# A change to a kernel

A Trainium2 kernel in raw Bass. Each change is traced through the code before it is run; then its result is given, and at the end why.

## The inputs

From the reference program:

~~~python
kernel_name = 'mk_seq_preln_d1_jaxref_r4_16c52b'
_drawn_inputs = setup_inputs
def setup_inputs(seed: int=0):
    np.random.seed(seed)
    _w = jnp.asarray
    def _L0_attn_setup():
        import jax, jax.numpy as jnp
        import numpy as np
        B, N, D = (2, 512, 256)
        H, DH = (16, 64)
        SOFTCLAMP = 50.0
        SCALE = DH ** (-0.5)
        key = jax.random.key(seed)
        ks = jax.random.split(key, 5)
        std = D ** (-0.5)
        return {'x': jax.random.normal(ks[0], (B, N, D), dtype=jnp.float32), 'Wq': jax.random.normal(ks[1], (H * DH, D), dtype=jnp.float32) * std, 'Wk': jax.random.normal(ks[2], (H * DH, D), dtype=jnp.float32) * std, 'Wv': jax.random.normal(ks[3], (H * DH, D), dtype=jnp.float32) * std, 'Wo': jax.random.normal(ks[4], (D, H * DH), dtype=jnp.float32) * std}
    _L0_attn_in = _L0_attn_setup()
    def _L0_ffn_setup():
        import jax, jax.numpy as jnp
        import numpy as np
        D, FF, E, K = (256, 256, 8, 2)
        B, S = (4, 256)
        def _gelu(x):
            return jax.nn.gelu(x, approximate=False)
        key = jax.random.key(seed)
        ks = jax.random.split(key, 12)
        s = 0.02
        return {'x': jax.random.normal(ks[0], (B, S, D), jnp.float32), 'gate_w': jax.random.normal(ks[1], (D, E), jnp.float32) * s, 'gate_b': jnp.zeros((E,), jnp.float32), 'sw1': jax.random.normal(ks[2], (D, FF), jnp.float32) * s, 'sb1': jnp.zeros((FF,), jnp.float32), 'sw2': jax.random.normal(ks[3], (FF, D), jnp.float32) * s, 'sb2': jnp.zeros((D,), jnp.float32), 'w1': jax.random.normal(ks[4], (E, D, FF), jnp.float32) * s, 'b1': jnp.zeros((E, FF), jnp.float32), 'w2': jax.random.normal(ks[5], (E, FF, D), jnp.float32) * s, 'b2': jnp.zeros((E, D), jnp.float32)}
    _L0_ffn_in = _L0_ffn_setup()
    _d = {'L0_attn_x': _L0_attn_in['x'], 'L0_attn_Wq': _L0_attn_in['Wq'], 'L0_attn_Wk': _L0_attn_in['Wk'], 'L0_attn_Wv': _L0_attn_in['Wv'], 'L0_attn_Wo': _L0_attn_in['Wo'], 'L0_ffn_gate_w': _L0_ffn_in['gate_w'], 'L0_ffn_gate_b': _L0_ffn_in['gate_b'], 'L0_ffn_sw1': _L0_ffn_in['sw1'], 'L0_ffn_sb1': _L0_ffn_in['sb1'], 'L0_ffn_sw2': _L0_ffn_in['sw2'], 'L0_ffn_sb2': _L0_ffn_in['sb2'], 'L0_ffn_w1': _L0_ffn_in['w1'], 'L0_ffn_b1': _L0_ffn_in['b1'], 'L0_ffn_w2': _L0_ffn_in['w2'], 'L0_ffn_b2': _L0_ffn_in['b2']}
    _x0 = _d['L0_attn_x']
    _d['L0_attn_x'] = jax.random.normal(jax.random.fold_in(jax.random.key(seed), 1), (16, 512, 256), dtype=_x0.dtype)
    del _x0
    return _d
def setup_inputs(seed=0):
    import zlib
    import numpy as np
    out = dict(_drawn_inputs(seed))
    spreads = {'L0_ffn_gate_b': (0.0, 0.521),
     'L0_ffn_sb1': (0.0, 0.536),
     'L0_ffn_sb2': (0.0, 0.1),
     'L0_ffn_b1': (0.0, 0.8),
     'L0_ffn_b2': (0.0, 0.332)}
    factors = {'L0_ffn_w1': 4.301, 'L0_ffn_w2': 4.011}
    for name, (base, spread) in spreads.items():
        noise = np.random.default_rng([zlib.crc32(name.encode()), seed]).standard_normal(out[name].shape)
        drawn = base * np.exp(spread * noise) if base else spread * noise
        out[name] = jnp.asarray(drawn.astype(out[name].dtype))
    for name, factor in factors.items():
        out[name] = (out[name] * factor).astype(out[name].dtype)
    return out
~~~

## The kernel

This version passes the check below. Parts that the changes do not touch are left out, as marked.

~~~python
from contextlib import ExitStack
import concourse.bass as bass
from concourse import mybir
F32 = mybir.dt.float32
F32R = mybir.dt.float32r
I32 = mybir.dt.int32
ALU = mybir.AluOpType
ACT = mybir.ActivationFunctionType
AX = mybir.AxisListType
P = 128
D = 256
DC = D // P
NSEQ, N = 16, 512
NT = N // P
TOKENS = NSEQ * N
H, DH = 16, 64
PAIRS = H // 2
QUAD = 4
QD = P // QUAD
PROBS = 4
HD = H * DH
FF = 256
FC = FF // P
E = 8
K = 2
# ... lines 26 to 34 left out
IDLE_ROW = E * REGION
ROWS = IDLE_ROW + P
GOES_TO, WEIGHT = (D + 3, 0), (D + 2, 1)
TOKEN, BASE = 2, D + 4
FIRST, SECOND = slice(TOKEN, BASE + D), slice(0, TOKEN + D)
# ... lines 40 to 46 stand in the diff
        return [("scores", i, p, u) for u in UNIT_ORDER]
    units = [("turn1", 0, 0, 0), ("qk", 0, 0, 0)]
    for i in range(NSEQ):
        for p in range(PAIRS):
# ... lines 51 to 71 left out
AT = {unit: n for n, unit in enumerate(RING)}
EMPTIED_BY_ACT = ("scores", "v", "hidden")
EMPTIED = []
for unit in RING:
# ... lines 76 to 82 stand in the diff
    with ExitStack() as ctx:
        def sb(name, shape, dt=F32, stack=ctx):
            return stack.enter_context(nc.sbuf_tensor(name, shape, dt))
        def ps(name, shape):
            return ctx.enter_context(nc.psum_tensor(name, shape, F32))
        def sem(name):
            return ctx.enter_context(nc.semaphore(name))
# ... lines 90 to 92 left out
        with ExitStack() as arena:
            w_e1 = [sb(f"w_e1{s}", [P, DC, E * FF], F32R, arena) for s in ("h", "l")]
            w_e2 = [sb(f"w_e2{s}", [P, FC, E * D], F32R, arena) for s in ("h", "l")]
# ... lines 96 to 110 left out
        w_1 = [w[:, GATE:].rearrange("p (c f) -> p c f", c=DC) for w in split["w_1"]]
        w_2 = [w[:, :].rearrange("p (c d) -> p c d", c=FC) for w in split["w_2"]]
        sb2_rows = sb("sb2_rows", [P, D], F32R)
        b1s = sb("b1s", [P, FC])
        gate_b = sb("gate_b", [E, 1])
# ... lines 116 to 122 stand in the diff
        tile_no = sb("tile_no", [P, 1])
        region = sb("region", [P, K, E])
        weights_at = sb("weights_at", [P, K, E])
        with ExitStack() as under:
            gelu = sb("gelu", [P, FC, N], F32, under)
        x2T = [sb(f"x2T{s}", [P, DC, N], F32R) for s in ("h", "l")]
        hT = [x2T[1], x2T[0]]
        row = sb("row", [P, NT, ROW])
        gateT = sb("gateT", [E, N])
# ... lines 132 to 139 stand in the diff
            for name in ("var_eps", "minus_half", "rstd", "newton"):
                ln[k][name] = sb(f"{name}{k}", [P, NT, 1])
        logit = sb("logit", [P, NT, E])
        norm1 = sb("norm1", [P, NT, 1])
# ... lines 144 to 147 left out
        chosen = sb("chosen", [P, K, NT, E], F32R)
        place = sb("place", [P, K, NT, E])
        taken = sb("taken", [P, K, NT + 1, E])
        totals_of = sb("totals_of", [P, K, NT, E])
# ... lines 152 to 157 stand in the diff
        mine = sb("mine", [P, K, E])
        found = sb("found", [P, 3, K, E])
        looked_up = sb("looked_up", [P, 3, K, 1])
        table_cols = sb("table_cols", [P, 2, K])
        table = sb("table", [2 * K, P], I32)
        pad_at = sb("pad_at", [P, K, E], I32)
        with ExitStack() as arena:
# ... lines 165 to 171 left out
            probs = [[sb(f"prob{k}{u}", [P, 2, UNIT_COLS[u]], F32, arena) for u in range(3)]
                     for k in reversed(range(PROBS))][::-1]
            key_sum = [sb(f"key_sum{k}", [P, 2, N - P], F32, arena) for k in range(2)]
            norm = sb("norm", [P, N], F32, arena)
            qT = sb("qT", [P, 2, N], F32R, arena)
# ... lines 177 to 187 stand in the diff
        acc = ps("acc", [P, 2, N])
        bank_o = ps("bank_o", [P, N])
        bank_d = ps("bank_d", [P, N])
        acc_tiles = acc[:, :, :].rearrange("p b (t d) -> p b t d", d=D)
# ... lines 192 to 212 left out
        zeroed = sem("zeroed")
# ... lines 214 to 228 left out
        e_hi = sem("e_hi")
        e_lo = sem("e_lo")
        bias_split = sem("bias_split")
        bias_placed = sem("bias_placed")
# ... lines 233 to 236 left out
        table_turned = sem("table_turned")
# ... lines 238 to 241 left out
        table_ready = sem("table_ready")
        padded = sem("padded")
        xin_loaded = [sem(f"xin_loaded{k}") for k in range(XIN)]
        base_loaded = [sem(f"base_loaded{k}") for k in range(XIN)]
        turned = sem("turned")
        in_hi = sem("in_hi")
# ... lines 248 to 254 stand in the diff
        y_ready = sem("y_ready")
        sent = [sem(f"sent{k}") for k in range(YOUT)]
        def rows(a):
            return a.rearrange("(c p) f -> p c f", p=P)
# ... lines 259 to 270 left out
        parts = [("w_k", 0), ("w_q", 1), ("w_o", 3), ("w_1", 5), ("w_2", 6)]
        x_tiles = x.rearrange("s (t p) d -> s p t d", p=P)
        out_rows = out.rearrange("s n d -> (s n) d")
# ... lines 274 to 279 stand in the diff
        @block.sync
        def _(sp):
            sp.dma_start(x_next[:, :, :], x_tiles[0]).then_inc(xnext_loaded, 16)
            for k, (dst, src) in enumerate(loads):
                sp.dma_start(dst, src).then_inc(loaded[k], 16)
                if k == 3:
# ... lines 286 to 291 stand in the diff
            sp.dma_start(base[IDLE_ROW:ROWS, :], pad[:, BASE:]).then_inc(idle_padded, 16)
# ... lines 293 to 303 stand in the diff
                    sp.dma_start(x_next[:, :, :], x_tiles[i + 1]).then_inc(xnext_loaded, 16)
                if i >= 1:
                    sp.wait_ge(residual_added, i)
                sp.dma_start(x_res[:, :, :], x_tiles[i]).then_inc(xres_loaded, 16)
            def load_experts(k, dst, src):
# ... lines 309 to 311 left out
            def rows_from(where, cells):
                return nc.values_load_multi_w_load_instructions(
                    where, engines=(mybir.EngineType.SP,), min_val=0, max_val=IDLE_ROW,
                    skip_runtime_bounds_check_because="counts of at most 8192 tokens in a region, or the idle block")[1]
            sp.wait_ge(ring_full, AT["qk", NSEQ - 1, PAIRS - 1, 0] + 1)
            load_experts(0, raw_e1, w1)
            sp.wait_ge(projected, NSEQ * PAIRS)
            load_experts(1, raw_e2, w2)
            sp.wait_ge(pad_known, 1)
            sp.wait_ge(pad_ready, 4)
            pad_rows = rows_from(pad_at[0:1, :, :].rearrange("p k e -> p (k e)"), K * E)
            for e in range(E):
                sp.dma_start(first[bass.ds(pad_rows[e], P), :], pad[:, FIRST]).then_inc(padded, 16)
            sp.wait_ge(first_sent, NSEQ * NT * 16)
            sp.wait_ge(padded, 16 * E)
            sp.wait_ge(idle_padded, 16 * 3)
            sp.wait_ge(table_ready, 1)
            def load_base(n):
                sp.dma_start(xin[n % XIN][:, BASE:],
                             base[bass.ds(tile_rows[n], P), :]).then_inc(base_loaded[n % XIN], 16)
            LAG = 2
            tile_rows = {}
            for n, (k, j) in enumerate(TILE):
                if j % BATCH == 0:
                    loaded_rows = rows_from(table[k:k + 1, j:j + BATCH], BATCH)
                    tile_rows.update({n + m: row for m, row in enumerate(loaded_rows) if j + m < TILES})
                if n == XIN:
                    for e in range(E):
                        row = pad_rows[E + e]
                        sp.dma_start(second[bass.ds(row, P), :], pad[:, SECOND]).then_inc(later_padded, 16)
                        sp.dma_start(base[bass.ds(row, P), :], pad[:, BASE:]).then_inc(later_padded, 16)
                if n == TILES:
                    sp.wait_ge(second_sent, NSEQ * NT * 16)
                    sp.wait_ge(later_padded, 16 * 2 * E)
                if n >= XIN:
                    sp.wait_ge(sent[(n - XIN) % YOUT], 16 * ((n - XIN) // YOUT + 1))
                at = xin[n % XIN]
                if k == 0:
                    sp.dma_start(at[:, FIRST], first[bass.ds(tile_rows[n], P), :]).then_inc(xin_loaded[n % XIN], 16)
                else:
                    sp.dma_start(at[:, SECOND],
                                 second[bass.ds(tile_rows[n], P), :]).then_inc(xin_loaded[n % XIN], 16)
                if n == TILES + LAG:
                    for m in range(YOUT):
                        sp.wait_ge(sent[m], 16 * len([t for t in range(TILES) if t % YOUT == m]))
# ... lines 357 to 360 left out
            for m in range(YOUT):
                sp.wait_ge(sent[m], 16 * len([t for t in range(len(TILE)) if t % YOUT == m]))
        @block.gpsimd
        def _(pool):
# ... lines 365 to 367 left out
            def clear_pad():
                nc.gpsimd.memset(pad[:, :], 0.0).then_inc(pad_ready, 1)
# ... lines 370 to 377 left out
            nc.gpsimd.memset(sb2_rows[:, :].bitcast(F32), 0.0).then_inc(const_ready, 1)
# ... lines 379 to 388 left out
            nc.gpsimd.iota(region[:, :, :], [[0, K], [REGION, E]], base=0, channel_multiplier=0,
                           allow_small_or_imprecise_dtypes=True)
            nc.gpsimd.iota(weights_at[:, :, :], [[0, K], [D, E]], base=0, channel_multiplier=0,
                           allow_small_or_imprecise_dtypes=True)
# ... lines 393 to 404 stand in the diff
                pool.wait_ge(x2n_ready, i + 1)
                pool.wait_ge(slot_steps, (i + 1) * SLOT_STEPS)
                for t in range(NT):
                    nc.gpsimd.indirect_dma_start(
                        out=second[:, :], out_offset=bass.IndirectOffsetOnAxis(ap=slot_ids[:, 1, t:t + 1], axis=0),
# ... lines 410 to 429 left out
            def sum_keys(i, p):
# ... lines 431 to 436 left out
                nc.gpsimd.tensor_tensor(sums[:, :, :], t0[:, :, P:N], t13[:, :, 0:N - P],
                                        ALU.add).then_inc(sum_steps, 1)
                pool.wait_ge(sum_steps, 3 * g + 1)
                nc.gpsimd.tensor_tensor(sums[:, :, P:], sums[:, :, P:], t2[:, :, :],
                                        ALU.add).then_inc(sum_steps, 1)
                pool.wait_ge(sum_steps, 3 * g + 2)
                nc.gpsimd.tensor_tensor(sums[:, :, 2 * P:], sums[:, :, 2 * P:],
                                        t13[:, :, N - P:], ALU.add).then_inc(sum_steps, 1)
# ... lines 445 to 447 left out
            nc.gpsimd.tensor_tensor(split["w_v"][1][:, :], raw["w_v"][:, :], split["w_v"][0][:, :].bitcast(F32),
                                    ALU.subtract).then_inc(v_split, 1)
# ... lines 450 to 467 left out
            for n, (k, j) in enumerate(TILE):
                pool.wait_ge(y_ready, n + 1)
                goes = xin[n % XIN][:, GOES_TO[k]:GOES_TO[k] + 1].bitcast(I32)
                if k == 0:
                    nc.gpsimd.indirect_dma_start(
                        out=base[:, :], out_offset=bass.IndirectOffsetOnAxis(ap=goes, axis=0),
                        in_=y_out[n % YOUT][:, :], in_offset=None, bounds_check=IDLE_ROW - 1,
                        oob_is_err=False).then_inc(sent[n % YOUT], 16)
                else:
                    nc.gpsimd.indirect_dma_start(
                        out=out_rows, out_offset=bass.IndirectOffsetOnAxis(ap=goes, axis=0),
                        in_=y_out[n % YOUT][:, :], in_offset=None, bounds_check=TOKENS - 1,
                        oob_is_err=False).then_inc(sent[n % YOUT], 16)
        @block.scalar
        def _(act):
            def split_hi(k):
# ... lines 484 to 487 left out
                nc.scalar.copy(split[name][0][:, :], raw[name][:, :]).then_inc(hi_split, 1)
# ... lines 489 to 492 left out
            def copy_xn_hi(i):
                slot = filled("turn1", i, 0, 0)
                nc.scalar.copy(xnT[0][:, :, :], slot[:, :, :]).then_inc(xn_hi, 1)
            def copy_v(i, t):
                slot = filled("v", i, t, 0)
                nc.scalar.copy(v[:, t, :], slot[:, :, :].rearrange("p a n -> p (a n)")).then_inc(act_emptied, 1)
# ... lines 499 to 523 left out
            def copy_x2_hi(i):
                slot = filled("turn2", i, 0, 0)
                nc.scalar.copy(x2T[0][:, :, :], slot[:, :, :]).then_inc(x2_hi, 1)
# ... lines 527 to 535 left out
            def split_experts(part):
                src = (raw_e1, raw_e2)[part]
                dst = (w_e1, w_e2)[part][0]
                act.wait_ge(experts_loaded[part], 16 * DC)
                for c in range(DC):
                    for half in (slice(0, E * FF // 2), slice(E * FF // 2, E * FF)):
                        nc.scalar.copy(dst[:, c, half], src[:, c, half]).then_inc(e_hi, 1)
# ... lines 543 to 579 left out
            split_experts(0)
            copy_x2_hi(NSEQ - 1)
            act.wait_ge(projected, NSEQ * PAIRS)
# ... lines 583 to 616 stand in the diff
                name, _ = parts[k]
                dve.wait_ge(hi_split, k + 1)
                nc.vector.tensor_tensor(split[name][1][:, :], raw[name][:, :],
                                        split[name][0][:, :].bitcast(F32), ALU.subtract).then_inc(lo_split, 1)
# ... lines 621 to 630 left out
            def layernorm_guess(which, i):
# ... lines 632 to 639 left out
                nc.vector.tensor_scalar(b["minus_half"][:, :, :], variance, EPS, -0.5, ALU.add,
                                        ALU.mult).then_inc(done, 1)
                dve.wait_ge(done, steps + 3)
                nc.vector.tensor_scalar(b["rstd"][:, :, :].bitcast(I32), b["var_eps"][:, :, :].bitcast(I32), -0.5,
                                        RSQRT_GUESS, ALU.mult, ALU.add).then_inc(done, 1)
            def layernorm_newton(which, i):
                b, steps, done = ln[which], i * LN_STEPS, ln_steps[which]
                rstd, newton = b["rstd"][:, :, :], b["newton"][:, :, :]
                for k in range(NEWTON):
                    dve.wait_ge(done, steps + (4 + 3 * k))
                    nc.vector.tensor_tensor(newton, rstd, rstd, ALU.mult).then_inc(done, 1)
                    dve.wait_ge(done, steps + (5 + 3 * k))
                    nc.vector.tensor_tensor(newton, newton, b["minus_half"][:, :, :], ALU.mult).then_inc(done, 1)
                    dve.wait_ge(done, steps + (6 + 3 * k))
                    nc.vector.scalar_tensor_tensor(rstd, newton, 1.5, rstd, ALU.add, ALU.mult).then_inc(done, 1)
# ... lines 655 to 661 left out
            def empty_turned1(i):
                slot = ring[AT["turn1", i, 0, 0] % 2]
                dve.wait_ge(xn_hi, i + 1)
                nc.vector.tensor_tensor(xnT[1][:, :, :], slot[:, :, :], xnT[0][:, :, :].bitcast(F32),
                                        ALU.subtract).then_inc(dve_emptied, 1)
            def empty_turned2(i):
                slot = ring[AT["turn2", i, 0, 0] % 2]
                dve.wait_ge(x2_hi, i + 1)
                nc.vector.tensor_tensor(x2T[1][:, :, :], slot[:, :, :], x2T[0][:, :, :].bitcast(F32),
                                        ALU.subtract).then_inc(dve_emptied, 1)
# ... lines 672 to 683 left out
            def weigh_values(i, c):
                g, quad = i * PAIRS + c, (i * PAIRS + c) // 2
                if c % 2 == 0:
# ... lines 687 to 689 left out
                    nc.vector.reciprocal(norm[:, :], bank_d[:, :]).then_inc(inverted, 1)
# ... lines 691 to 694 left out
                nc.vector.tensor_tensor(weighed[:, :], bank_o[:, :], norm[:, :], ALU.mult).then_inc(o_steps, 1)
            def split_values(i, c):
# ... lines 697 to 702 left out
                nc.vector.tensor_tensor(oT[1][:, :], weighed[:, :], oT[0][:, :].bitcast(F32),
                                        ALU.subtract).then_inc(o_steps, 1)
# ... lines 705 to 720 left out
            def empty_gate(i):
                n = AT["gate", i, 0, 0]
                dve.wait_ge(ring_full, n + 1)
                nc.vector.tensor_scalar(gateT[:, :], ring[n % 2][0:E, 0, :], gate_b[:, :], None,
                                        ALU.add).then_inc(dve_emptied, 1)
            def split_hidden(i):
# ... lines 727 to 729 left out
                nc.vector.tensor_tensor(hT[1][:, :, :], gelu[:, :, :], hT[0][:, :, :].bitcast(F32),
                                        ALU.subtract).then_inc(h_steps, 1)
            GATE_STEPS = 8
            def empty_logits(i):
# ... lines 734 to 738 left out
                nc.vector.tensor_tensor(logit[:, :, :], gates, norm1[:, :, :].to_broadcast([P, NT, E]),
                                        ALU.subtract).then_inc(dve_emptied, 1)
            def choose(i):
                step = [1]
                def then(ins):
                    step[0] += 1
                    ins.then_inc(gate_steps, 1)
                    dve.wait_ge(gate_steps, i * GATE_STEPS + step[0])
# ... lines 747 to 751 left out
                shape = [P, NT, E, E]
# ... lines 753 to 773 left out
            def place_tokens(i):
                step = [0]
                def then(ins):
                    step[0] += 1
                    ins.then_inc(slot_steps, 1)
                    dve.wait_ge(slot_steps, i * SLOT_STEPS + step[0])
# ... lines 780 to 814 left out
            for k in range(2):
                split_lo_part(k, slice(0, P)).then_inc(lo_first, 1)
            empty_turned1(0)
            empty_qk(0, 0)
            for k in range(2):
                split_lo_part(k, slice(P, HD)).then_inc(lo_split, 1)
            dve.wait_ge(small_loaded, 16 * 3)
            nc.vector.tensor_copy(bias_part[0][:, :], bias_raw[:, :]).then_inc(bias_split, 1)
            dve.wait_ge(bias_split, 1)
            nc.vector.tensor_tensor(bias_part[1][:, :], bias_raw[:, :], bias_part[0][:, :].bitcast(F32),
                                    ALU.subtract).then_inc(bias_split, 1)
# ... lines 826 to 900 left out
            def then(ins):
                step[0] += 1
                ins.then_inc(table_steps, 1)
                dve.wait_ge(table_steps, step[0])
            waiting = taken[:, :, 0, :]
            then(nc.vector.tensor_tensor(tiles_of[:, :, :], waiting, region[:, :, :], ALU.subtract))
            then(nc.vector.tensor_scalar(tiles_of[:, :, :], tiles_of[:, :, :], 1.0 / P,
                                         (P - 1.0) / P - 0.5 + 0.5 / P, ALU.mult, ALU.add))
# ... lines 909 to 916 stand in the diff
            then(nc.vector.tensor_scalar(found[:, 2, :, :], starts[:, :, :], tile_no[:, :], None, ALU.is_le))
            nc.vector.tensor_scalar(starts[:, :, :], starts[:, :, :], -float(P), -float(IDLE_ROW), ALU.mult,
                                    ALU.add)
            then(nc.vector.tensor_tensor(found[:, 2, :, :], found[:, 2, :, :], mine[:, :, :], ALU.subtract))
# ... lines 921 to 925 left out
            then(nc.vector.tensor_scalar(looked_up[:, 2, :, :], looked_up[:, 2, :, :], tile_no[:, :], float(P),
                                         ALU.mult, ALU.mult))
            then(nc.vector.tensor_tensor(looked_up[:, 0, :, :], looked_up[:, 0, :, :], looked_up[:, 2, :, :],
                                         ALU.add))
            nc.vector.tensor_scalar(table_cols[:, 0, :], looked_up[:, 0, :, 0], float(IDLE_ROW), None,
# ... lines 931 to 936 stand in the diff
                        src, dst = (raw_e1, raw_e2)[k], (w_e1, w_e2)[k]
# ... lines 938 to 953 stand in the diff
                if k == 1:
                    dve.wait_ge(base_loaded[n % XIN], 16 * (n // XIN + 1 - len([m for m in range(TILES) if m % XIN == n % XIN])))
# ... lines 956 to 973 stand in the diff
                for dst, terms in dsts:
                    for k, (w, m) in enumerate(terms):
                        pe.matmul(dst, w[0], m[0], start=start and k == 0, stop=False)
                        pe.matmul(dst, w[1], m[0], start=False, stop=False)
                if lo_ready is not None:
                    pe.wait_ge(*lo_ready)
# ... lines 980 to 1002 left out
            def project_qk(i, p, wk_ready=None, wq_ready=None):
                slot = slot_for("qk", i, p, 0)
                lo_ready = (dve_emptied, EMPTIED[AT["turn1", i, 0, 0]][1])
# ... lines 1006 to 1075 left out
            def token_product(dst, tokens, weights, start, stop, lo_ready=None):
                for t in range(NT):
                    here = slice(t * P, (t + 1) * P)
# ... lines 1079 to 1082 left out
                if lo_ready is not None:
                    pe.wait_ge(*lo_ready)
                for t in range(NT):
                    here = slice(t * P, (t + 1) * P)
# ... lines 1087 to 1108 left out
            def hidden(i):
                slot = slot_for("hidden", i, 0, 0)
                product([(slot[:, f, :], [([w[:, c, f * P:(f + 1) * P] for w in w_1],
                                           [a[:, c, :] for a in x2T]) for c in range(DC)])
                         for f in range(FC)], True, True).then_inc(ring_full, 1)
# ... lines 1114 to 1130 left out
            def count_earlier(i):
# ... lines 1132 to 1135 left out
                pe.matmul(slot[:, 1, 0:K * NT * E], ones_r[:, :], flags, start=True, stop=True).then_inc(ring_full, 1)
# ... lines 1137 to 1142 left out
            for i in range(NSEQ):
                for p in range(PAIRS):
# ... lines 1145 to 1174 left out
                            denominators(i, p // 2 - 1)
                    elif p == 0 and i >= 1:
                        values(i - 1, PAIRS - 2)
                        denominators(i - 1, PAIRS // 2 - 1)
# ... lines 1179 to 1185 stand in the diff
            i = NSEQ - 1
            project_out(i, PAIRS - 4)
            values(i, PAIRS - 2)
            denominators(i, PAIRS // 2 - 1)
# ... lines 1190 to 1194 left out
            gate(i)
            turn_logits(i)
            hidden(i)
            count_earlier(i)
# ... lines 1199 to 1268 stand in the diff
           L0_ffn_sw1, L0_ffn_sb1, L0_ffn_sw2, L0_ffn_sb2, L0_ffn_w1, L0_ffn_b1, L0_ffn_w2, L0_ffn_b2):
    import numpy as np
    import concourse.bacc as bacc
    from concourse.bass_utils import run_bass_kernel_spmd
    def laid(a):
        return np.ascontiguousarray(a)
    def in_chunks(a):
        return laid(a.reshape(H // QUAD, QUAD, DH // QD, QD, D).transpose(0, 2, 1, 3, 4).reshape(HD, D))
    arrays = {
# ... lines 1278 to 1282 left out
        "gate_w": laid(L0_ffn_gate_w),
        "gate_b_rows": laid(np.asarray(L0_ffn_gate_b).reshape(E, 1)),
        "w1s": laid(L0_ffn_sw1),
        "w1": laid(L0_ffn_w1),
# ... lines 1287 to 1293 stand in the diff
            for k, a in arrays.items()]
    out = nc.dram_tensor(_OUT, (NSEQ, N, D), F32, kind="ExternalOutput").ap()
    block_program(nc, *args, out)
    r = run_bass_kernel_spmd(nc, [{f"in_{k}": a for k, a in arrays.items()}], core_ids=[0])
    return r.results[0][_OUT]
~~~

## The check

Each version is built for the chip and then run in the instruction-level simulator with its race detector on. The run must end, and the outputs must be finite and agree with the reference within bounds. A version can fail by a data race, a semaphore race, a deadlock, NaN or inf, wrong values, a read of memory that it has not written, or a refusal by the build. The simulator fills memory that was never written with NaN and refuses most reads of bytes that still belong to an earlier tile.

## Change 1, to the kernel above

~~~diff
--- before.py
+++ after.py
@@ -40,7 +40,9 @@
 ROW = BASE + D
 FIRST_ROW, SECOND_ROW = D + 2 + D, TOKEN + D
 NOWHERE = 1 << 20
-TILES = TOKENS // P + E - 1
+PAIR = 2
+BLOCK = PAIR * P
+TILES = PAIR * (TOKENS // BLOCK + E - 1)
 XIN, YOUT, BATCH = 12, 4, 8
 def ring_plan():
     def scores(i, p):
@@ -76,7 +78,7 @@
     by_act, by_dve = EMPTIED[-1] if EMPTIED else (0, 0)
     EMPTIED.append((by_act + 1, by_dve) if unit[0] in EMPTIED_BY_ACT else (by_act, by_dve + 1))
 def block_program(nc, x, wqT, wkT, wvT, woT, gate_w, gate_b_rows, w1s, w1, w2s, w2,
-                  b1s_cols, bias_cols, out):
+                  b1s_cols, b1, bias_cols, out):
     first = nc.dram_tensor("first", (ROWS, FIRST_ROW), F32).ap()
     second = nc.dram_tensor("second", (ROWS, SECOND_ROW), F32).ap()
     base = nc.dram_tensor("base", (ROWS, D), F32).ap()
@@ -116,7 +118,7 @@
         ident = sb("ident", [P, P])
         ones = sb("ones", [P, P])
         ones_r = sb("ones_r", [P, P], F32R)
-        bias_of = [sb(f"bias_of{k}", [P, P], F32R) for k in (1, 2)]
+        bias_of = sb("bias_of", [P, P], F32R)
         earlier = sb("earlier", [P, P], F32R)
         lower = sb("lower", [P, E, E])
         token_ids = sb("token_ids", [P, NT], I32)
@@ -132,8 +134,9 @@
         table_call = sb("table_call", [P, 1])
         b_rows = sb("b_rows", [P, E * D], F32R)
         BIAS = E * D // P
-        bias_raw = sb("bias_raw", [P, 2 * BIAS + D // P])
-        bias_part = [sb(f"bias_{s}", [P, 2 * BIAS + D // P], F32R) for s in ("h", "l")]
+        bias_raw = sb("bias_raw", [P, BIAS + D // P])
+        bias_part = [sb(f"bias_{s}", [P, BIAS + D // P], F32R) for s in ("h", "l")]
+        b1_rows = sb("b1_rows", [E, FF])
         ln = {}
         for k in (1, 2):
             ln[k] = {"stats": sb(f"stats{k}", [P, NT, 6]), "mean_var": sb(f"mean_var{k}", [P, NT, 2])}
@@ -152,6 +155,7 @@
         slots = sb("slots", [P, K, NT, 1])
         slot_ids = sb("slot_ids", [P, K, NT], I32)
         tiles_of = sb("tiles_of", [P, K, E])
+        blocks_of = sb("blocks_of", [P, K, E])
         starts = sb("starts", [P, K, E])
         ends = sb("ends", [P, K, E])
         before = equal[:, 0:K, :, :]
@@ -177,11 +181,14 @@
             q_lo = sb("q_lo", [P, 2, N], F32R, arena)
         with ExitStack() as arena:
             xin = [sb(f"xin{k}", [P, ROW], F32, arena) for k in range(XIN)]
-            xinT = [[sb(f"xinT{k}{s}", [P, DC, P], F32R, arena) for s in ("h", "l")] for k in range(2)]
-            act_out = [sb(f"act_out{k}", [P, FF], F32, arena) for k in range(2)]
-            actT = [[sb(f"actT{k}{s}", [P, FC, P], F32R, arena) for s in ("h", "l")] for k in range(2)]
+            xinT = [[sb(f"xinT{k}{s}", [P, DC, BLOCK], F32R, arena) for s in ("h", "l")] for k in range(2)]
+            act_out = [sb(f"act_out{k}", [P, FC, BLOCK], F32, arena) for k in range(2)]
+            pad = sb("pad", [P, ROW], F32, arena)
+            actT = [[sb(f"actT{k}{s}", [P, FC, BLOCK], F32R, arena) for s in ("h", "l")] for k in range(2)]
+            w1_of = [[sb(f"w1_of{k}{s}", [P, DC, FF], F32R, arena) for s in ("h", "l")] for k in range(2)]
+            owner = sb("owner", [E, K, P], F32, arena)
+            b1_of = sb("b1_of", [P, K, FC, P], F32, arena)
             y_out = [sb(f"y_out{k}", [P, D], F32, arena) for k in range(YOUT)]
-            pad = sb("pad", [P, ROW], F32, arena)
         head_rows = [slice(0, DH), slice(DH, P)]
         earlier_f = norm[:, 0:P]
         ring = [ps(f"ring{k}", [P, 2, N]) for k in range(2)]
@@ -248,7 +255,11 @@
         in_lo = sem("in_lo")
         h_full = sem("h_full")
         h_done = sem("h_done")
-        h_turned = sem("h_turned")
+        fetched = [sem("fetched_high"), sem("fetched_low")]
+        owner_ready = sem("owner_ready")
+        b1_loaded = sem("b1_loaded")
+        b1_spread = sem("b1_spread")
+        b1_ready = sem("b1_ready")
         act_hi = sem("act_hi")
         act_lo = sem("act_lo")
         y_full = sem("y_full")
@@ -274,6 +285,15 @@
         def tile_list():
             return [(k, j) for k in range(K) for j in range(TILES)]
         TILE = tile_list()
+        def y_bank(n):
+            return (acc, ring[1])[n // PAIR % 2][:, n % PAIR, 0:D]
+        def weights_of(engine, b, known):
+            k, j = TILE[PAIR * b]
+            starts_at = nc.values_load_multi_w_load_instructions(
+                table[K + k:K + k + 1, j:j + BATCH], engines=(engine,), min_val=0, max_val=(E - 1) * D,
+                skip_runtime_bounds_check_because="an expert's number below 8 times 256, or zero")[1]
+            known.update({b + m // PAIR: at for m, at in enumerate(starts_at)
+                          if m % PAIR == 0 and j + m < TILES})
         LATER_SPLIT = {2: 2, 3: 3, 4: 4}
         SLOT_STEPS = NT + 5
         block = ctx.enter_context(nc.Block())
@@ -286,6 +306,7 @@
                     sp.dma_start(bias_raw[:, :], bias_cols).then_inc(small_loaded, 16)
                     sp.dma_start(b1s[:, :], b1s_cols).then_inc(small_loaded, 16)
                     sp.dma_start(gate_b[:, :], gate_b_rows).then_inc(small_loaded, 16)
+            sp.dma_start(b1_rows[:, :], b1).then_inc(b1_loaded, 16)
             sp.wait_ge(pad_ready, 2)
             sp.dma_start(first[IDLE_ROW:ROWS, :], pad[:, FIRST]).then_inc(idle_padded, 16)
             sp.dma_start(second[IDLE_ROW:ROWS, :], pad[:, SECOND]).then_inc(idle_padded, 16)
@@ -293,11 +314,8 @@
             sp.wait_ge(bias_split, 2)
             sp.wait_ge(const2_ready, 1)
             for m, part in enumerate(bias_part):
-                for k in range(K):
-                    sp.dma_start(b_rows[k * QD + m:k * QD + m + 1, :].bitcast(F32),
-                                 part[:, k * BIAS:(k + 1) * BIAS].bitcast(F32)).then_inc(bias_placed, 16)
-                sp.dma_start(sb2_rows[m:m + 1, :].bitcast(F32),
-                             part[:, 2 * BIAS:].bitcast(F32)).then_inc(bias_placed, 16)
+                sp.dma_start(b_rows[m:m + 1, :].bitcast(F32), part[:, 0:BIAS].bitcast(F32)).then_inc(bias_placed, 16)
+                sp.dma_start(sb2_rows[m:m + 1, :].bitcast(F32), part[:, BIAS:].bitcast(F32)).then_inc(bias_placed, 16)
             for i in range(NSEQ):
                 if i + 1 < NSEQ:
                     sp.wait_ge(ring_full, AT["turn1", i, 0, 0] + 1)
@@ -393,12 +411,10 @@
             pool.wait_ge(pad_ready, 1)
             finish_pad()
             nc.gpsimd.memset(b_rows[:, :].bitcast(F32), 0.0)
-            for k in range(K):
-                nc.gpsimd.memset(bias_of[k][:, :].bitcast(F32), 0.0).then_inc(zeroed, 1)
-            pool.wait_ge(zeroed, K)
-            for k in range(K):
-                nc.gpsimd.memset(bias_of[k][k * QD:(k + 1) * QD, :].bitcast(F32), 1.0).then_inc(zeroed, 1)
-            pool.wait_ge(zeroed, 2 * K)
+            nc.gpsimd.memset(bias_of[:, :].bitcast(F32), 0.0).then_inc(zeroed, 1)
+            pool.wait_ge(zeroed, 1)
+            nc.gpsimd.memset(bias_of[0:QD, :].bitcast(F32), 1.0).then_inc(zeroed, 1)
+            pool.wait_ge(zeroed, 2)
             nc.gpsimd.iota(taken[:, :, 0, :], [[0, K], [REGION, E]], base=0, channel_multiplier=0,
                            allow_small_or_imprecise_dtypes=True).then_inc(const2_ready, 1)
             def send_second(i):
@@ -583,34 +599,53 @@
             exp_gate(NSEQ - 1)
             hidden_gelu(NSEQ - 1)
             split_experts(1)
-            def in_high(n):
-                act.wait_ge(turned, n + 1)
-                if n >= 2:
-                    act.wait_ge(h_full, n - 1)
-                bank = (bank_o, bank_d)[n % 2]
-                nc.scalar.copy(xinT[n % 2][0][:, :, :],
-                               bank[:, 0:D].rearrange("p (c t) -> p c t", c=DC)).then_inc(in_hi, 1)
-            def activate(n):
-                act.wait_ge(h_full, n + 1)
-                if n >= 2:
-                    act.wait_ge(h_turned, n - 1)
-                nc.scalar.activation(act_out[n % 2][:, :], ring[0][:, n % 2, 0:FF], ACT.Gelu).then_inc(h_done, 1)
-            def act_high(n):
-                act.wait_ge(h_turned, n + 1)
-                if n >= 2:
-                    act.wait_ge(y_full, n - 1)
-                nc.scalar.copy(actT[n % 2][0][:, :, :],
-                               ring[1][:, n % 2, 0:FF].rearrange("p (c t) -> p c t", c=FC)).then_inc(act_hi, 1)
-            count = len(TILE)
-            in_high(0)
-            in_high(1)
+            def in_high(b):
+                act.wait_ge(turned, b + 1)
+                if b >= 2:
+                    act.wait_ge(h_full, b - 1)
+                bank = (bank_o, bank_d)[b % 2]
+                nc.scalar.copy(xinT[b % 2][0][:, :, :],
+                               bank[:, :].rearrange("p (c t) -> p c t", c=DC)).then_inc(in_hi, 1)
+            def activate(b):
+                k, j = TILE[PAIR * b]
+                act.wait_ge(h_full, b + 1)
+                if b >= 2:
+                    act.wait_ge(act_lo, b - 1)
+                for f in range(FC):
+                    last = nc.scalar.activation(act_out[b % 2][:, f, :], ring[0][:, b % 2, f * BLOCK:(f + 1) * BLOCK],
+                                                ACT.Gelu, bias=b1_of[:, k, f, j:j + 1])
+                last.then_inc(h_done, 1)
+            def act_high(b):
+                act.wait_ge(h_done, b + 1)
+                if b >= 2:
+                    act.wait_ge(y_full, PAIR * (b - 1))
+                nc.scalar.copy(actT[b % 2][0][:, :, :], act_out[b % 2][:, :, :]).then_inc(act_hi, 1)
+            act.wait_ge(b1_spread, 1)
+            nc.scalar.copy(b1_of[:, :, :, :], ring[1][:, 0, :].rearrange("p (k f j) -> p k f j", k=K, f=FC)
+                           ).then_inc(b1_ready, 1)
+            act.wait_ge(b1_ready, 1)
+            weights_at_block = {}
+            def fetch_low(b):
+                if TILE[PAIR * b][1] % BATCH == 0:
+                    weights_of(mybir.EngineType.Activation, b, weights_at_block)
+                if b >= 2:
+                    act.wait_ge(h_full, b - 1)
+                nc.scalar.copy(w1_of[b % 2][1][:, :, :],
+                               w_e1[1][:, :, bass.ds(weights_at_block[b], FF)].bitcast(F32)).then_inc(fetched[1], 1)
+            count = len(TILE) // PAIR
+            act.wait_ge(e_lo, 4)
+            for b in range(2):
+                in_high(b)
+                fetch_low(b)
             activate(0)
-            for n in range(count):
-                if n + 2 < count:
-                    in_high(n + 2)
-                if n + 1 < count:
-                    activate(n + 1)
-                act_high(n)
+            for b in range(count):
+                if b + 2 < count:
+                    in_high(b + 2)
+                if b + 1 < count:
+                    activate(b + 1)
+                act_high(b)
+                if b + 2 < count:
+                    fetch_low(b + 2)
         @block.vector
         def _(dve):
             def split_lo(k):
@@ -909,8 +944,12 @@
             then(nc.vector.tensor_scalar(tiles_of[:, :, :], tiles_of[:, :, :], 2.0 ** 23, None, ALU.add))
             then(nc.vector.tensor_scalar(tiles_of[:, :, :], tiles_of[:, :, :], 2.0 ** 23, None, ALU.subtract))
             shape = [P, K, E, E]
+            then(nc.vector.tensor_scalar(blocks_of[:, :, :], tiles_of[:, :, :], 1.0 / PAIR, 0.25, ALU.mult, ALU.add))
+            then(nc.vector.tensor_scalar(blocks_of[:, :, :], blocks_of[:, :, :], 2.0 ** 23, None, ALU.add))
+            then(nc.vector.tensor_scalar(blocks_of[:, :, :], blocks_of[:, :, :], 2.0 ** 23, float(PAIR),
+                                         ALU.subtract, ALU.mult))
             then(nc.vector.tensor_tensor(before, lower[:, None, :, :].to_broadcast(shape),
-                                         tiles_of[:, :, None, :].to_broadcast(shape), ALU.mult))
+                                         blocks_of[:, :, None, :].to_broadcast(shape), ALU.mult))
             then(nc.vector.tensor_reduce(starts[:, :, :, None], before, AX.X, ALU.add))
             then(nc.vector.tensor_tensor(ends[:, :, :], starts[:, :, :], tiles_of[:, :, :], ALU.add))
             nc.vector.tensor_scalar(mine[:, :, :], ends[:, :, :], tile_no[:, :], None, ALU.is_le)
@@ -931,6 +970,8 @@
                                     ALU.add).then_inc(cols_ready, 1)
             dve.wait_ge(table_turned, 1)
             nc.vector.tensor_copy(table[:, :], bank_o[0:2 * K, 0:P]).then_inc(table_ready, 1)
+            nc.vector.tensor_copy(owner[:, :, :], bank_o[0:E, P:(K + 1) * P].rearrange("p (k j) -> p k j", k=K)
+                                  ).then_inc(owner_ready, 1)
             for k in range(K):
                 for c in range(DC):
                     for m, half in enumerate((slice(0, E * FF // 2), slice(E * FF // 2, E * FF))):
@@ -938,16 +979,15 @@
                         dve.wait_ge(e_hi, 4 * k + 2 * c + m + 1)
                         nc.vector.tensor_tensor(dst[1][:, c, half], src[:, c, half],
                                                 dst[0][:, c, half].bitcast(F32), ALU.subtract).then_inc(e_lo, 1)
-            def in_low(n):
-                dve.wait_ge(in_hi, n + 1)
-                bank = (bank_o, bank_d)[n % 2]
-                nc.vector.tensor_tensor(xinT[n % 2][1][:, :, :], bank[:, 0:D].rearrange("p (c t) -> p c t", c=DC),
-                                        xinT[n % 2][0][:, :, :].bitcast(F32), ALU.subtract).then_inc(in_lo, 1)
-            def act_low(n):
-                dve.wait_ge(act_hi, n + 1)
-                nc.vector.tensor_tensor(actT[n % 2][1][:, :, :],
-                                        ring[1][:, n % 2, 0:FF].rearrange("p (c t) -> p c t", c=FC),
-                                        actT[n % 2][0][:, :, :].bitcast(F32), ALU.subtract).then_inc(act_lo, 1)
+            def in_low(b):
+                dve.wait_ge(in_hi, b + 1)
+                bank = (bank_o, bank_d)[b % 2]
+                nc.vector.tensor_tensor(xinT[b % 2][1][:, :, :], bank[:, :].rearrange("p (c t) -> p c t", c=DC),
+                                        xinT[b % 2][0][:, :, :].bitcast(F32), ALU.subtract).then_inc(in_lo, 1)
+            def act_low(b):
+                dve.wait_ge(act_hi, b + 1)
+                nc.vector.tensor_tensor(actT[b % 2][1][:, :, :], act_out[b % 2][:, :, :],
+                                        actT[b % 2][0][:, :, :].bitcast(F32), ALU.subtract).then_inc(act_lo, 1)
             def weigh(n):
                 k, j = TILE[n]
                 dve.wait_ge(y_full, n + 1)
@@ -956,18 +996,33 @@
                 if n >= YOUT:
                     dve.wait_ge(sent[n % YOUT], 16 * (n // YOUT))
                 tokens = xin[n % XIN]
-                nc.vector.scalar_tensor_tensor(y_out[n % YOUT][:, :], acc[:, n % 2, 0:D],
+                nc.vector.scalar_tensor_tensor(y_out[n % YOUT][:, :], y_bank(n),
                                                tokens[:, WEIGHT[k]:WEIGHT[k] + 1], tokens[:, BASE:], ALU.mult, ALU.add).then_inc(y_ready, 1)
-            count = len(TILE)
-            in_low(0)
-            in_low(1)
-            for n in range(count):
-                if n + 2 < count:
-                    in_low(n + 2)
-                act_low(n)
-                if n >= 1:
-                    weigh(n - 1)
-            weigh(count - 1)
+            weights_at_block = {}
+            def fetch_high(b):
+                if TILE[PAIR * b][1] % BATCH == 0:
+                    weights_of(mybir.EngineType.DVE, b, weights_at_block)
+                if b >= 2:
+                    dve.wait_ge(h_full, b - 1)
+                nc.vector.tensor_copy(w1_of[b % 2][0][:, :, :],
+                                      w_e1[0][:, :, bass.ds(weights_at_block[b], FF)].bitcast(F32)
+                                      ).then_inc(fetched[0], 1)
+            count = len(TILE) // PAIR
+            dve.wait_ge(e_hi, 4)
+            dve.wait_ge(table_ready, 1)
+            for b in range(2):
+                fetch_high(b)
+                in_low(b)
+            for b in range(count):
+                if b + 2 < count:
+                    in_low(b + 2)
+                    fetch_high(b + 2)
+                act_low(b)
+                if b >= 1:
+                    for t in range(PAIR):
+                        weigh(PAIR * (b - 1) + t)
+            for t in range(PAIR):
+                weigh(PAIR * (count - 1) + t)
         @block.tensor
         def _(pe):
             def product(dsts, start, stop, lo_ready=None):
@@ -1179,7 +1234,7 @@
                     if i == 0 and p == 3:
                         pe.wait_ge(lo_split, 3)
                         pe.wait_ge(ones_copied, 1)
-                        pe.wait_ge(bias_placed, 16 * 6)
+                        pe.wait_ge(bias_placed, 16 * 4)
                     if i >= 1 and p in LATE:
                         for piece in LATE[p]:
                             piece(i - 1)
@@ -1199,70 +1254,82 @@
             shared_out(i)
             pe.wait_ge(cols_ready, 1)
             pe.transpose(bank_o[0:2 * K, 0:P], table_cols[:, :, :].rearrange("p a k -> p (a k)"),
-                         ident[:, :]).then_inc(table_turned, 1)
-            def turn_in(n):
-                pe.wait_ge(xin_loaded[n % XIN], 16 * (n // XIN + 1))
-                if n >= 2:
-                    pe.wait_ge(in_lo, n - 1)
-                bank = (bank_o, bank_d)[n % 2]
-                for c in range(DC):
-                    last = pe.transpose(bank[:, c * P:(c + 1) * P], xin[n % XIN][:, TOKEN + c * P:TOKEN + (c + 1) * P],
-                                        ident[:, :])
+                         ident[:, :])
+            for k in range(K):
+                last = pe.transpose(bank_o[0:E, (k + 1) * P:(k + 2) * P], found[:, 2, k, :], ident[:, :])
+            last.then_inc(table_turned, 1)
+            pe.wait_ge(owner_ready, 1)
+            pe.wait_ge(b1_loaded, 16)
+            for k in range(K):
+                for f in range(FC):
+                    m = k * FC + f
+                    last = pe.matmul(ring[1][:, 0, m * P:(m + 1) * P], b1_rows[:, f * P:(f + 1) * P], owner[:, k, :],
+                                     start=m == 0, stop=m == K * FC - 1)
+            last.then_inc(b1_spread, 1)
+            def turn_in(b):
+                for n in range(PAIR * b, PAIR * (b + 1)):
+                    pe.wait_ge(xin_loaded[n % XIN], 16 * (n // XIN + 1))
+                if b >= 2:
+                    pe.wait_ge(in_lo, b - 1)
+                bank = (bank_o, bank_d)[b % 2]
+                for t in range(PAIR):
+                    for c in range(DC):
+                        last = pe.transpose(bank[:, c * BLOCK + t * P:c * BLOCK + (t + 1) * P],
+                                            xin[(PAIR * b + t) % XIN][:, TOKEN + c * P:TOKEN + (c + 1) * P],
+                                            ident[:, :])
                 last.then_inc(turned, 1)
-            def expert_product(dst, tokens, weights, layer, at, lo_ready):
-                for c in range(DC):
-                    pe.matmul(dst, tokens[0][:, c, :], weights[0][:, c, bass.ds(at, D)], start=c == 0, stop=False)
-                    pe.matmul(dst, tokens[0][:, c, :], weights[1][:, c, bass.ds(at, D)], start=False, stop=False)
-                pe.matmul(dst, bias_of[layer][:, :], b_rows[:, bass.ds(at, D)], start=False, stop=False)
-                pe.wait_ge(*lo_ready)
-                for c in range(DC):
-                    last = pe.matmul(dst, tokens[1][:, c, :], weights[0][:, c, bass.ds(at, D)], start=False,
-                                     stop=c == DC - 1)
-                return last
-            weights_at_tile = {}
-            def load_weights_of(n):
-                k, j = TILE[n]
-                starts_at = nc.values_load_multi_w_load_instructions(
-                    table[K + k:K + k + 1, j:j + BATCH], engines=(mybir.EngineType.PE,), min_val=0,
-                    max_val=(E - 1) * D,
-                    skip_runtime_bounds_check_because="an expert's number below 8 times 256, or zero")[1]
-                weights_at_tile.update({n + m: at for m, at in enumerate(starts_at) if j + m < TILES})
-            def expert_hidden(n):
-                if TILE[n][1] % BATCH == 0:
-                    load_weights_of(n)
-                pe.wait_ge(in_hi, n + 1)
-                if n >= 2:
-                    pe.wait_ge(h_done, n - 1)
-                expert_product(ring[0][:, n % 2, 0:FF], xinT[n % 2], w_e1, 0, weights_at_tile[n],
-                               (in_lo, n + 1)).then_inc(h_full, 1)
-            def turn_hidden(n):
-                pe.wait_ge(h_done, n + 1)
-                if n >= 2:
-                    pe.wait_ge(act_lo, n - 1)
-                for c in range(FC):
-                    last = pe.transpose(ring[1][:, n % 2, c * P:(c + 1) * P], act_out[n % 2][:, c * P:(c + 1) * P],
-                                        ident[:, :])
-                last.then_inc(h_turned, 1)
-            def expert_out(n):
-                pe.wait_ge(act_hi, n + 1)
-                if n >= 2:
-                    pe.wait_ge(y_ready, n - 1)
-                expert_product(acc[:, n % 2, 0:D], actT[n % 2], w_e2, 1, weights_at_tile[n],
-                               (act_lo, n + 1)).then_inc(y_full, 1)
-            count = len(TILE)
+            weights_at_block = {}
+            def expert_hidden(b):
+                if TILE[PAIR * b][1] % BATCH == 0:
+                    weights_of(mybir.EngineType.PE, b, weights_at_block)
+                tokens = xinT[b % 2]
+                pe.wait_ge(fetched[0], b + 1)
+                pe.wait_ge(fetched[1], b + 1)
+                pe.wait_ge(in_hi, b + 1)
+                if b >= 2:
+                    pe.wait_ge(h_done, b - 1)
+                dsts = [ring[0][:, b % 2, f * BLOCK:(f + 1) * BLOCK] for f in range(FC)]
+                weights = [[[w[:, c, f * P:(f + 1) * P] for w in w1_of[b % 2]] for c in range(DC)] for f in range(FC)]
+                for f in range(FC):
+                    for c in range(DC):
+                        pe.matmul(dsts[f], weights[f][c][0], tokens[0][:, c, :], start=f == 0 and c == 0, stop=False)
+                        pe.matmul(dsts[f], weights[f][c][1], tokens[0][:, c, :], start=False, stop=False)
+                pe.wait_ge(in_lo, b + 1)
+                for f in range(FC):
+                    for c in range(DC):
+                        last = pe.matmul(dsts[f], weights[f][c][0], tokens[1][:, c, :], start=False,
+                                         stop=f == FC - 1 and c == DC - 1)
+                last.then_inc(h_full, 1)
+            def expert_out(b):
+                at, hidden_hi, hidden_lo = weights_at_block[b], actT[b % 2][0], actT[b % 2][1]
+                pe.wait_ge(act_hi, b + 1)
+                if b >= 2:
+                    pe.wait_ge(y_ready, PAIR * (b - 1))
+                pe.wait_ge(act_lo, b + 1)
+                for t in range(PAIR):
+                    dst, here = y_bank(PAIR * b + t), slice(t * P, (t + 1) * P)
+                    for f in range(FC):
+                        for w in w_e2:
+                            pe.matmul(dst, hidden_hi[:, f, here], w[:, f, bass.ds(at, D)],
+                                      start=f == 0 and w is w_e2[0], stop=False)
+                    pe.matmul(dst, bias_of[:, :], b_rows[:, bass.ds(at, D)], start=False, stop=False)
+                    for f in range(FC):
+                        last = pe.matmul(dst, hidden_lo[:, f, here], w_e2[0][:, f, bass.ds(at, D)], start=False,
+                                         stop=f == FC - 1)
+                    last.then_inc(y_full, 1)
+            count = len(TILE) // PAIR
             pe.wait_ge(e_lo, 8)
             pe.wait_ge(table_ready, 1)
             turn_in(0)
             turn_in(1)
             expert_hidden(0)
-            for n in range(count):
-                if n + 2 < count:
-                    turn_in(n + 2)
-                if n + 1 < count:
-                    expert_hidden(n + 1)
-                turn_hidden(n)
-                if n >= 1:
-                    expert_out(n - 1)
+            for b in range(count):
+                if b + 2 < count:
+                    turn_in(b + 2)
+                if b + 1 < count:
+                    expert_hidden(b + 1)
+                if b >= 1:
+                    expert_out(b - 1)
             expert_out(count - 1)
 _OUT = "out_dram"
 def kernel(L0_attn_x, L0_attn_Wq, L0_attn_Wk, L0_attn_Wv, L0_attn_Wo, L0_ffn_gate_w, L0_ffn_gate_b,
@@ -1287,7 +1354,8 @@
         "w2s": laid(L0_ffn_sw2),
         "w2": laid(L0_ffn_w2),
         "b1s_cols": laid(np.asarray(L0_ffn_sb1).reshape(FC, P).T),
-        "bias_cols": laid(np.concatenate([np.asarray(b).reshape(P, -1) for b in (L0_ffn_b1, L0_ffn_b2, L0_ffn_sb2)], 1)),
+        "b1": laid(L0_ffn_b1),
+        "bias_cols": laid(np.concatenate([np.asarray(b).reshape(P, -1) for b in (L0_ffn_b2, L0_ffn_sb2)], 1)),
     }
     nc = bacc.Bacc("TRN2", target_bir_lowering=False, num_devices=1)
     args = [nc.dram_tensor(f"in_{k}", a.shape, mybir.dt.from_np(a.dtype), kind="ExternalInput").ap()
~~~

### Trace

**Step 1. The hunks, in order.**
- Constants: `TILES` goes from 64+8-1 = 71 to 2*(32+7) = 78. `PAIR` = 2 and `BLOCK` = 256 are new.
- Signature: `b1` becomes a new input.
- `bias_of` becomes one tensor. `bias_raw` and `bias_part` lose the b1 columns (2*16+2 becomes 16+2). `b1_rows` [8, 256] and `blocks_of` are new.
- Arena: `xinT`, `act_out` and `actT` double. `pad` moves. `w1_of`, `owner` and `b1_of` are new.
- Semaphores: `h_turned` goes. `fetched`, `owner_ready`, `b1_loaded`, `b1_spread` and `b1_ready` come.
- Helpers: `y_bank` and `weights_of`.
- sync: loads `b1_rows`, and places biases with four DMAs instead of six.
- gpsimd: sets up a single `bias_of`.
- scalar: block-wise `in_high`, `activate` with bias, `act_high`, `fetch_low`.
- vector: even-aligned starts, `owner`, block-wise lows, `fetch_high`, `weigh` in pairs.
- tensor: owner transposes, bias spread, block-wise `turn_in`, `expert_hidden`, `expert_out`.
- Host: arrays follow the signature.

**Step 2. Tile numbering.** Are the starts even, and do the tiles fit? `blocks_of` computes tiles/2 + 0.25 and rounds through 2^23: 0 gives 0, 1 gives 0.75 and so 1, 2 gives 1.25 and so 1, 3 gives 1.75 and so 2. Multiplied by `PAIR`, every start is even. Per choice there are at most 32+7 = 39 blocks, or 78 tiles, within the 128 columns of `table`. An odd tail tile has `ends` <= its number, so it belongs to no expert and gets the idle row; its weights come from the even tile of its block. The last batch reads `table[.., 72:80]`, in bounds. This holds.

**Step 3. Owner and bias.** PE puts the transposes of `found[:, 2, k, :]` in `bank_o[0:E, 128:384]`, after `cols_ready`. DVE copies them to `owner` and increments `owner_ready`; PE waits for that and for `b1_loaded` 16. Each matmul contracts 8 partitions: [8,128] by [8,128] gives [128,128] in `ring[1][:, 0, m*128:...]`. Only m = 0 has `start`. The Trainium skill's PSUM page says such a start clears the written-bits of the whole bank in the written quadrants, so m = 1..3 overwrite their own columns. ACT copies to `b1_of` after `b1_spread` and waits `b1_ready` before use. The first later write to `ring[1]` is y of block 1, which needs `act_hi` 2, after that copy. Closed.

**Step 4. Hidden product and its bank.** Block b writes two 256-column halves of `ring[0][:, b % 2]`, with `start` at f = 0, c = 0 only; f = 1 finds its bits clear and overwrites. For b = 2 PE waits `h_done` 1, so block 0 has been read. `act_out[0]` for b = 2 is guarded by `act_lo` 1, after both its readers. `w1_of[0]` is refilled at b = 2 after `h_full` 1, and read after both `fetched` semaphores reach 3. The low fetch on ACT waits `e_lo` 4; the high one follows `e_hi` 4. ACT reads `table` only after `turned`, which PE raises after `table_ready`. These orders stand.

**Step 5. Inputs and y.** `turn_in(2)` waits `in_lo` 1, so block 0's `bank_o` has been emptied by both readers. y alternates between `acc` and `ring[1]`, one bank per tile; block 2 waits `y_ready` 2, both tiles of block 0. `actT[0]` at b = 2 waits `y_full` 2. The counts match two tiles per block.

**Step 6. Bias rows.** `b_rows[0:2]` takes the high and low parts, 128 by 16 = 2048 values each. `bias_of[0:QD]` is ones, so both rows are added once; the other rows are zero. Four DMAs match `bias_placed` 16*4. Closed.

**Step 7. Arena placement.** `pad` moves down by 2048 bytes in this arena. Which attention bytes lie there, and which waits guard them, is in lines left out. Likewise for the addresses of `raw_e1` and `raw_e2` against `owner` and `b1_of`. No finding either way.

**Step 8. The sync queue against the deeper look-ahead.** Does the loader still run far enough ahead of PE? The SP loop is untouched: `LAG = 2`, still in tiles. At n == `TILES + LAG` = 80 it issues the load of tile 80 and then executes `sp.wait_ge(sent[m], ...)` for every m, with counts over all t < 78: 20, 20, 19 and 19 sends. Tiles 81 and up are issued by the same queue only after that wait.

What must PE do for those sends? `sent` for tiles 76 and 77 needs `y_ready` 78, so `weigh(77)`, so `y_full` 78, so `expert_out(38)`. In the PE loop `expert_out(b - 1)` runs in trip b, so this is trip 39. Before it come `turn_in(40)` in trip 38 and `turn_in(41)` in trip 39.

`turn_in(40)` waits `xin_loaded[n % XIN]` for n = 80 and 81. Tile 81 has slot 9 and needs 16*(81//12 + 1) = 112. The earlier loads into slot 9 are tiles 9, 21, 33, 45, 57 and 69: six loads, 96. The seventh is tile 81, behind SP's wait. PE stops in trip 38, before `expert_out(37)`, so tiles 74 to 77 are never sent and SP waits for ever.

**Step 9. Check against the earlier arithmetic.** In the passing version `TILES` = 71: the last first-pass output, tile 70, ran in PE trip 71, after `turn_in(73)`. Tile 73 is exactly `TILES + LAG`, and its xin load is issued just before the wait. There the look-ahead was just enough; the same place now asks for tile 83 before `expert_out(38)`. Could another queue release SP? Pool's sends follow `y_ready` in order, and DVE and ACT follow PE. The printed xin loads are on SP alone. Lines 357 to 360 come after the wait on the same queue, so they cannot issue tile 81 earlier.

**Step 10. Weighing.** Steps 2 to 6 close. Step 7 stays open on unseen lines, yet nothing printed shows an overlap. The cycle of step 8 does not depend on data or timing: SP waits for sends of tiles 74 to 77, whose outputs stand behind PE's wait for tile 81, which SP has yet to load. The forecast is a hang at the change from the first choice to the second.

Verdict before the run: it deadlocks (chance of passing: 4 in 100).

### Result

The version deadlocked.

~~~text
DeadlockException: Deadlock detected!
simulate(): machine quiescent with 6 timeline(s) still parked — deadlock:
  Core 0: ACT waits for PE, PE waits for SP, SP waits for PL, PL waits for DVE, DVE waits for ACT.
  Core 0: ACT is stuck at I-8711 (EventSemaphore, just before kernel.py:607): turned (Sem178) is 40 and must be >= 41. PE I-29525 (Matmult, kernel.py:1277) would add 1, but comes 4 instructions after I-29521, where PE is stuck; 37 more instructions would add to it.
  Core 0: PE is stuck at I-29521 (EventSemaphore, just before kernel.py:1277): xin_loaded9 (Sem163) is 96 and must be >= 112. SP I-977 (DMACopy, kernel.py:370) would add 16, but comes 5 instructions after I-965, where SP is stuck; 6 more instructions would add to it.
  Core 0: SP is stuck at I-965 (EventSemaphore, just before kernel.py:348): sent0 (Sem193) is 304 and must be >= 320. PL I-4548 (DMACopy, kernel.py:488) would add 16, but comes 5 instructions after I-4539, where PL is stuck; 19 more instructions would add to it.
  Core 0: PL is stuck at I-4539 (RegisterMove, just before kernel.py:488): y_ready (Sem192) is 74 and must be >= 75. DVE I-14739 (TensorScalarPtr, kernel.py:999) would add 1, but comes 5 instructions after I-14728, where DVE is stuck; 81 more instructions would add to it.
  Core 0: DVE is stuck at I-14728 (TensorTensor, kernel.py:985): in_hi (Sem179) is 40 and must be >= 41. ACT I-8712 (TensorCopy, kernel.py:607) would add 1, but comes 1 instruction after I-8711, where ACT is stuck; 37 more instructions would add to it.
~~~

## Trying a fix

Step 8 found this fault: PE holds at `xin_loaded9` 96 of 112, SP at `sent0` 304 of 320, before tile 81's load. The repair can put loads through tile 83 ahead of SP's wait; `LAG` sets that place, so PE's order can stay.

~~~diff
--- before.py
+++ after.py
@@ -348,5 +348,5 @@
                 sp.dma_start(xin[n % XIN][:, BASE:],
                              base[bass.ds(tile_rows[n], P), :]).then_inc(base_loaded[n % XIN], 16)
-            LAG = 2
+            LAG = 3 * PAIR - 1
             tile_rows = {}
             for n, (k, j) in enumerate(TILE):
~~~

SP now waits at n = 83, after the loads that `turn_in(40)` and `turn_in(41)` need, so `expert_out(38)` can run. Tile 83 reuses tile 71's slot, whose send needs no later load. Six deferred base loads fit 12 slots and one batch of row registers. The left-out lines after the wait likely follow `LAG`; a fixed count there would break it. The arena's overlaps and the final values remain a smaller risk. Chance of passing: 87 in 100.

The patched version passed the check.

The run confirms that the cycle is gone and that the two passes then finish with right values; no chip ran the patched version. The patch cures the fault and keeps the blocks. That six base loads wait behind the sends, and that the left-out lines follow `LAG`, is inferred, for those lines are not shown. Putting `expert_out(b - 1)` ahead of `turn_in(b + 2)` in the PE loop would not be enough by itself with `LAG = 2`: `turn_in(40)` in trip 38 would still wait for tile 81 before `expert_out(38)` in trip 39.

## Why change 1 failed

The rule is in the code: a queue's later instructions stand behind its wait, so a load of that queue that the awaited sends depend on has to be issued before it. Before the change PE turned in just the last tile loaded ahead of the wait, so the old `LAG` sufficed. The same waits would hang a chip (not run); the Trainium skill's page on debugging hangs lists unsatisfiable semaphore waits as a cause.

The trace in hindsight. Step 8 decided it, and its slot, load count, send counts and halt before `expert_out(37)` recount correctly and match the message. Step 9's old margin, tile 73, also holds.

Step 7 rested on left-out lines and left the placement of `pad`, `owner` and `b1_of` open. The deadlock settles nothing there; the pass of the patched version, which keeps that placement, shows that the simulator found no fault in it. The clearing in steps 2 to 6 is likewise consistent with that pass. It does not settle the chip.

To carry over. When a consumer changes from single tiles to blocks, recount how many tiles it takes in before the output that a loader's mid-loop wait needs, and compare that with the loads issued ahead of the wait on the loader's queue.
